# A change to a kernel

A Trainium2 kernel in raw Bass. Each change is traced through the code before it is run; then its result is given, and at the end why.

## The inputs

From the reference program:

~~~python
kernel_name = 'mk_adaln_ffn_d2_seqx_r8_970bf7'
~~~

The reference program's inputs, by name, type and shape:

~~~text
x: float32 [2, 512, 128]
cond_1024: float32 [2, 128]
itok_BxS_2_50255: int32 [2, 512]
L0_cond_weight: float32 [128, 128]
L0_ffn_w1: float32 [512, 128]
L0_ffn_conv_w: float32 [512, 1, 3]
L0_ffn_conv_b: float32 [512]
L0_ffn_w2: float32 [128, 512]
L1_cond_time_maa_k: float32 [128]
L1_cond_time_maa_r: float32 [128]
L1_cond_w_recept: float32 [128, 128]
L1_cond_w_key: float32 [16, 128, 256]
L1_cond_w_value: float32 [16, 256, 128]
L1_ffn_gamma_x: float32 [128]
L1_ffn_gamma_slot: float32 [128]
L1_ffn_slot_embeds: float32 [8, 64, 128]
L1_ffn_w1: float32 [128, 512]
L1_ffn_w2: float32 [512, 128]
~~~

## The kernel

This version passes the check below. Parts that the changes do not touch are left out, as marked.

~~~python
import concourse.bass as bass
from concourse import mybir
from contextlib import ExitStack
def adaln_ffn_depth2_kernel(
    nc: bass.Bass,
    x: bass.AP,
    cond: bass.AP,
    token_ids: bass.AP,
    l0_cond_w: bass.AP,
    l0_w1: bass.AP,
    l0_conv_w: bass.AP,
    l0_conv_b: bass.AP,
# ... lines 13 to 24 left out
):
# ... lines 26 to 31 left out
    X = mybir.AxisListType.X
    P = 128
    B, S, D = x.shape
    H = l0_w1.shape[0]
    E, _, F = w_key.shape
    NS = slot_embeds.shape[0] * slot_embeds.shape[1]
# ... lines 38 to 40 left out
    T = N // P
    TB = S // P
    HC = H // P
    FC = F // P
    JS = NS // P
# ... lines 46 to 51 left out
    NCH = B * HC
# ... lines 53 to 56 left out
    MAGIC = 12582912.0
# ... lines 58 to 61 left out
    with ctx:
        def sb(name, shape, dt=fp32):
            return ctx.enter_context(nc.sbuf_tensor(name, shape, dt))
        def sem(name):
            return ctx.enter_context(nc.semaphore(name))
        x_sb = sb("x_sb", [P, T, D])
        w0 = sb("w0", [P, D])
# ... lines 69 to 74 stand in the diff
        vcols = sb("vcols", [P, HC + 4])
        cb = vcols[:, 0:HC]
        mk, mr, gx, gs = (vcols[:, HC + n:HC + n + 1] for n in range(4))
        ids = sb("ids", [T, P], i32)
        wr = sb("wr", [P, D])
# ... lines 80 to 84 left out
        ident = sb("ident", [P, P])
        ones = sb("ones", [P, P])
# ... lines 87 to 91 left out
        magic = sb("magic", [P, 2])
        neghalf = sb("neghalf", [P, TB])
        ys = sb("ys", [P, 2, B])
        w0sq = sb("w0sq", [P, D])
        dcol = sb("dcol", [P, 2, B])
        ddiag = sb("ddiag", [P, B, P])
        dvec = sb("dvec", [P, B, D])
        xTs = sb("xTs", [P, B, S])
        x1 = sb("x1", [P, T, D])
        xqf = sb("xqf", [P, T, D])
        xqh = sb("xqh", [P, B, S], fp32r)
        xql = sb("xql", [P, B, S], fp32r)
        stat = sb("stat", [P, 12, T])
        beta = sb("beta", [P, 8])
        w1t = sb("w1t", [P, HC, D])
        w2t = sb("w2t", [P, H])
        wq1T = sb("wq1T", [P, H], fp32r)
        wq2T = sb("wq2T", [P, HC, D], bf16)
        conv = sb("conv", [P, 2, S])
# ... lines 111 to 115 left out
        idf = sb("idf", [T, P])
        ecol = sb("ecol", [P, T])
# ... lines 118 to 122 left out
        NP = 4
# ... lines 124 to 133 left out
        hrel = conv
        hsq = sb("hsq", [P, NQ, QUAD, FC, C])
        eoh = perm[:, 0, :]
        eol = perm[:, 1, :]
        gate = sb("gate", [P, B, S])
# ... lines 139 to 144 stand in the diff
        seT = w2t
        seTh = wq1T
        seTl = sb("seTl", [P, NS], fp32r)
        rowsum = sb("rowsum", [P, 3, NL])
        prob = hsq[:, :, :, :, :].rearrange("p q a c n -> p (q a c n)")[:, 0:3 * S].rearrange("p (r n) -> p r n", r=3)
        dispP = wkey[:, :, :].rearrange("p e f -> p (e f)").rearrange("p (b i n) -> p b i n", b=B, i=TB)
# ... lines 151 to 156 left out
        def bank(k):
            return ps[:, 512 * k:512 * k + 512]
        x_in = [sem(f"x_in{b}") for b in range(B)]
        w0_in = sem("w0_in")
        w1_in = sem("w1_in")
# ... lines 162 to 168 left out
        conv_in = sem("conv_in")
# ... lines 170 to 174 left out
        const_ready = sem("const_ready")
        mod_ops = sem("mod_ops")
        dsum_ready = sem("dsum_ready")
        zTl_ready = sem("zTl_ready")
# ... lines 179 to 184 left out
        dcol_ready = sem("dcol_ready")
        dvec_ready = sem("dvec_ready")
        xT0_ready = sem("xT0_ready")
        xTs_ready = sem("xTs_ready")
        modl_ready = sem("modl_ready")
        x1_ready = sem("x1_ready")
        wabs_ready = sem("wabs_ready")
        wsum_ready = sem("wsum_ready")
        beta_ready = sem("beta_ready")
        w1t_ready = sem("w1t_ready")
        w2t_ready = sem("w2t_ready")
        w1T_ready = sem("w1T_ready")
        w2T_ready = sem("w2T_ready")
# ... lines 198 to 203 stand in the diff
        xqh_ready = sem("xqh_ready")
        xql_ready = sem("xql_ready")
        h_ready = sem("h_ready")
        centre_ready = sem("centre_ready")
        taps_done = sem("taps_done")
        g_ready = sem("g_ready")
# ... lines 210 to 227 left out
        id_ops = sem("id_ops")
        ecolT_ready = sem("ecolT_ready")
        ecol_ready = sem("ecol_ready")
# ... lines 231 to 257 left out
        z_ready = sem("z_ready")
# ... lines 259 to 263 left out
        zT_ready = sem("zT_ready")
# ... lines 265 to 270 left out
        dispP_ready = sem("dispP_ready")
        combP_ready = sem("combP_ready")
        slots_ready = sem("slots_ready")
        slotsT_ready = sem("slotsT_ready")
# ... lines 275 to 279 left out
        res_ready = sem("res_ready")
        stored = sem("stored")
        NCONST = 12
# ... lines 283 to 307 stand in the diff
        def is_dispatch(u):
            return u % (JS + TB) < JS
        def n_dispatch(u):
            return JS * (u // (JS + TB)) + min(u % (JS + TB) + 1, JS)
# ... lines 312 to 315 left out
        def _(sp):
# ... lines 317 to 319 left out
            sp.dma_start(w1_sb[:, :, :], l0_w1.rearrange("(c p) d -> p c d", p=P)).then_inc(w1_in, 16)
            sp.dma_start(w2_sb[:, :], l0_w2).then_inc(w2_in, 16)
# ... lines 322 to 333 left out
        def _(pool):
            pool.memset(ones[:, :], 1.0).then_inc(const_ready, 1)
            pool.memset(ident[:, :], 0.0).then_inc(const_ready, 1)
            pool.memset(upper[:, :], 1.0).then_inc(const_ready, 1)
            pool.wait_ge(const_ready, 3)
# ... lines 339 to 350 left out
            pool.iota(iota_s[:, :], pattern=[[1, N]], base=0, channel_multiplier=0,
                      allow_small_or_imprecise_dtypes=True).then_inc(const_ready, 1)
            pool.wait_ge(dcol_ready, 1)
            pool.wait_ge(const_ready, 10)
            pool.tensor_tensor(dcol[:, 1, :], dcol[:, 0, :], neghalf[:, 0:B], ALU.pow).then_inc(drms_ready, 1)
            pool.wait_ge(slot_ready, 1)
            pool.wait_ge(const_ready, NCONST)
            pool.tensor_tensor(diag[:, :, :], ident[:, :].unsqueeze(1).to_broadcast([P, T, P]),
                               route[:, 3, :].unsqueeze(2).to_broadcast([P, T, P]), ALU.mult).then_inc(diag_ready, 1)
# ... lines 360 to 363 left out
            pool.tensor_tensor(rowsum[:, 2, 0:JS], stat[:, 10, 0:JS], neghalf[:, 0:JS], ALU.pow).then_inc(serms, 1)
# ... lines 365 to 368 left out
            for b in range(B):
                c = slice(TB * b, TB * b + TB)
                pool.wait_ge(zsum_ready, TB * (b + 1))
                pool.tensor_scalar(stat[:, 8, c], stat[:, 0, c], 1e-24, None, ALU.max).then_inc(zclip_ready, 1)
                pool.wait_ge(zclip_ready, b + 1)
                pool.tensor_tensor(stat[:, 9, c], stat[:, 8, c], neghalf[:, :], ALU.pow).then_inc(zrms_ready, 1)
        @block.scalar
        def _(act):
# ... lines 377 to 379 left out
            act.dma_start(cw[:, :, :], l0_conv_w.rearrange("(c p) o k -> p c (o k)", p=P)).then_inc(conv_in, 16)
            act.dma_start(vrows[0:HC, :], l0_conv_b.rearrange("(c p) -> c p", p=P)).then_inc(vec_in, 16)
            for n, v in enumerate((maa_k, maa_r, gamma_x, gamma_slot)):
                act.dma_start(vrows[HC + n:HC + n + 1, :], v.rearrange("(o p) -> o p", o=1)).then_inc(vec_in, 16)
# ... lines 384 to 389 stand in the diff
            act.wait_ge(drow_ready, 1)
# ... lines 391 to 396 stand in the diff
                act.wait_ge(xqT_ready, b + 1)
                act.activation(xqh[:, b, :], bank(b), ACT.Copy).then_inc(xqh_ready, 1)
            act.wait_ge(w2T_ready, 1)
            act.activation(wq2T[:, :, :], bank(6).rearrange("p (c d) -> p c d", c=HC), ACT.Identity,
                           bias=magic[:, 1:2]).then_inc(wq2_ready, 1)
            def slot_rows(half):
                act.wait_ge(row_ready, half + 1)
                act.activation(slotrow[:, HALF * half:HALF * half + HALF], bank(7), ACT.Copy)\
                    .then_inc(slotrow_ready, 1)
            def centre_tap(k):
# ... lines 407 to 421 stand in the diff
                if t >= 2:
                    act.wait_ge(hqT_ready, t - 1)
                act.activation(hr2[:, t % 2, :], tail_bank("G", t), ACT.Identity, bias=magic[:, 0:1],
                               scale=stat[:, 5, t:t + 1]).then_inc(hround_ready, 1)
            def take_hidden(t):
# ... lines 427 to 429 left out
                act.activation(hq[:, t % 2, :, :], tail_bank("Q", t).rearrange("p (c n) -> p c n", c=HC),
                               ACT.Identity, bias=magic[:, 1:2]).then_inc(hq_ready, 1)
# ... lines 432 to 435 left out
            def take_xk_hi(t):
                act.wait_ge(xkT_ready, t + 1)
                if t >= 2:
                    act.wait_ge(disp_added, t - 1)
                act.activation(xkh[:, t % 2, :], tail_bank("K", t)[:, 0:P], ACT.Copy).then_inc(xkh_ready, 1)
# ... lines 441 to 445 left out
                    slot_rows(k - 1)
            for s in range(STEPS):
# ... lines 448 to 464 stand in the diff
            act.activation(wrT[:, :], bank(3)[:, 0:D], ACT.Copy).then_inc(wrTs_ready, 1)
            for q in range(NQ):
# ... lines 467 to 471 left out
            act.wait_ge(gam_ready, 2)
            act.activation(seT[:, :], bank(2), ACT.Copy, scale=beta[:, 3:4]).then_inc(seT_ready, 1)
# ... lines 474 to 479 stand in the diff
            def z_squares(b):
                act.wait_ge(zT_ready, b + 1)
                for i in range(TB):
                    t = TB * b + i
                    act.activation(zsq[:, b, P * i:P * i + P], bank(6 + b)[:, P * i:P * i + P], ACT.Square,
                                   accum_out=stat[:, 0, t:t + 1]).then_inc(zsum_ready, 1)
            def take_zn_hi(b):
# ... lines 487 to 495 stand in the diff
                    act.wait_ge(probT_ready, u - 2)
                act.activation(prob[:, u % 3, :], bank(u % 4), ACT.Exp, bias=rowsum[:, 0, u:u + 1],
                               accum_out=rowsum[:, 1, u:u + 1]).then_inc(exp_ready, 1)
            def take_dispP(u):
                b, j = u // (JS + TB), u % (JS + TB)
                act.wait_ge(probT_ready, u + 1)
# ... lines 502 to 507 stand in the diff
                    take_dispP(u - 2)
            for b in range(B):
# ... lines 510 to 514 left out
        def _(dve):
            dve.wait_ge(condT_ready, 1)
            dve.tensor_copy(condT[:, :], bank(6)[:, 0:B]).then_inc(mod_ops, 1)
            dve.wait_ge(mod_ops, 1)
            dve.tensor_scalar(ys[:, 0, :], condT[:, :], IN_SCALE, None, ALU.mult).then_inc(mod_ops, 1)
            dve.wait_ge(mod_ops, 2)
            dve.tensor_tensor(ys[:, 1, :], ys[:, 0, :], ys[:, 0, :], ALU.mult).then_inc(mod_ops, 1)
            dve.wait_ge(w0_in, 16)
            dve.tensor_tensor(w0sq[:, :], w0[:, :], w0[:, :], ALU.mult).then_inc(mod_ops, 1)
            dve.wait_ge(ids_in, 16)
# ... lines 525 to 609 stand in the diff
            dve.wait_ge(se_in, 16)
            for j in range(JS):
                dve.scalar_tensor_tensor(sen[:, j, :], se[:, j, :], 1.0, se[:, j, :], ALU.mult, ALU.mult,
                                         accum_out=stat[:, 11, j:j + 1]).then_inc(sestat, 1) if j == JS - 1 else \
                    dve.scalar_tensor_tensor(sen[:, j, :], se[:, j, :], 1.0, se[:, j, :], ALU.mult, ALU.mult,
                                             accum_out=stat[:, 11, j:j + 1])
            dve.wait_ge(sestat, 1)
            dve.tensor_scalar(stat[:, 10, 0:JS], stat[:, 11, 0:JS], 1e-24, None, ALU.max).then_inc(sestat, 1)
            dve.tensor_copy(xT[:, :, 0:1], condT[:, :].unsqueeze(2)).then_inc(edge_ready, 1)
# ... lines 619 to 634 stand in the diff
                    dve.wait_ge(gT_ready, t + 1)
                    dve.tensor_reduce(stat[:, 4, t:t + 1], tail_bank("G", t), X, ALU.max,
                                      apply_absolute_value=True).then_inc(hstat, 1)
                elif part == 1:
                    dve.wait_ge(hstat, 4 * t + 1)
                    dve.tensor_scalar(stat[:, 7, t:t + 1], stat[:, 4, t:t + 1], 1e-5, 1.0 / 127.0,
                                      ALU.max, ALU.mult).then_inc(hstat, 1)
                else:
                    dve.wait_ge(hstat, 4 * t + 2)
                    dve.reciprocal(stat[:, 5, t:t + 1], stat[:, 7, t:t + 1]).then_inc(hstat, 1)
                    dve.tensor_scalar(stat[:, 6, t:t + 1], stat[:, 7, t:t + 1], beta[:, 5:6], None, ALU.mult)\
                        .then_inc(hstat, 1)
            def one_hot(t):
                dve.wait_ge(const_ready, NCONST)
                dve.wait_ge(disp_added, t - NP + 1)
                dve.tensor_scalar(perm[:, t % NP, :], iota_s[:, :], route[:, 3, t:t + 1], None, ALU.is_equal)\
                    .then_inc(perm_late, 1)
            def residual(t):
                dve.wait_ge(o_ready, t + 1)
                dve.wait_ge(hstat, 4 * t + 4)
                dve.scalar_tensor_tensor(xn[:, t, :], tail_bank("O", t)[:, 0:D], stat[:, 6, t:t + 1], x_sb[:, t, :],
                                         ALU.mult, ALU.add).then_inc(xn_ready, 1)
            def token_shift(q):
# ... lines 658 to 664 left out
                dve.tensor_tensor(dx[:, :], xT[:, b, o:o + 2 * P], cur, ALU.subtract).then_inc(dx_ready, 1)
# ... lines 666 to 672 left out
            def take_xk_lo(t):
                dve.wait_ge(xkh_ready, t + 1)
                dve.tensor_tensor(xkl[:, t % 2, :], tail_bank("K", t)[:, 0:P], xkh[:, t % 2, :], ALU.subtract)\
                    .then_inc(xkl_ready, 1)
            for k in range(HC):
                outer_tap(k, True)
# ... lines 679 to 705 stand in the diff
                        dve.tensor_scalar(sen[:, j, :], se[:, j, :], rowsum[:, 2, j:j + 1], None, ALU.mult)\
                            .then_inc(sen_ready, 1)
            dve.wait_ge(disp_added, T)
            dve.tensor_copy(dispT[:, HALF:N], bank(1)).then_inc(dispV_ready, 1)
            for q in range(NQ):
                dve.wait_ge(hrel_ready, q + 1)
                dve.tensor_tensor(hsq[:, q, :, :, :].rearrange("p a c n -> p (a c n)"), hrel[:, q % 2, :],
                                  bank(4 + q), ALU.mult).then_inc(hsq_ready, 1)
# ... lines 714 to 716 left out
            dve.tensor_tensor(seTl[:, :], seT[:, :], seTh[:, :], ALU.subtract).then_inc(seT_halves, 1)
            for hf in range(NH):
# ... lines 719 to 729 stand in the diff
                                      stat[:, 9, t:t + 1], None, ALU.mult).then_inc(zn_ready, 1)
# ... lines 731 to 742 stand in the diff
                        .then_inc(max_ready, 1)
                if 1 <= u <= NL:
                    v = u - 1
                    dve.wait_ge(exp_ready, v + 1)
                    dve.reciprocal(rowsum[:, 2, v:v + 1], rowsum[:, 1, v:v + 1]).then_inc(den_ready, 1)
                    if is_dispatch(v):
                        dve.wait_ge(den_ready, v + 1)
                        dve.tensor_scalar(prob[:, v % 3, :], prob[:, v % 3, :], rowsum[:, 2, v:v + 1], None,
                                          ALU.mult).then_inc(prob_ready, 1)
                if u >= 2 and not is_dispatch(u - 2):
                    b, i = (u - 2) // (JS + TB), (u - 2) % (JS + TB) - JS
# ... lines 754 to 760 stand in the diff
                dve.wait_ge(down_ready, b + 1)
                dve.tensor_copy(proc[:, b, :, :], bank(6).rearrange("p (j d) -> p j d", j=JS)).then_inc(proc_ready, 1)
                for i in range(TB):
                    t = TB * b + i
                    u = (JS + TB) * b + JS + i
                    dve.wait_ge(mix_ready, t + 1)
                    dve.wait_ge(den_ready, u + 1)
                    dve.scalar_tensor_tensor(res[:, t, :], mix_bank(t), rowsum[:, 2, u:u + 1],
                                             xn[:, t, :], ALU.mult, ALU.add).then_inc(res_ready, 1)
        @block.tensor
        def _(pe):
            mm = nc.tensor.matmul
            turn = nc.tensor.transpose
            pe.wait_ge(const_ready, 6)
            pe.wait_ge(cond_in, 16)
            turn(bank(6)[:, 0:B], crows[:, :], ident[0:B, 0:B]).then_inc(condT_ready, 1)
            for b in range(B):
                pe.wait_ge(x_in[b], 16)
# ... lines 779 to 790 stand in the diff
                    pe.wait_ge(mod_ops, 5)
                for i in range(TB):
# ... lines 793 to 801 stand in the diff
            mm(cnt, upper[:, :], oh, start=True, stop=False)
            for k in range(1, T):
                last = mm(cnt[:, E * k:T * E], onesb[:, :], oh[:, 0:(T - k) * E], start=False, stop=(k == T - 1))
# ... lines 805 to 823 stand in the diff
                last = turn(bank(6)[:, P * c:P * c + P], w2t[:, P * c:P * c + P], ident[:, :])
            last.then_inc(w2T_ready, 1)
            def slot_rows(half):
# ... lines 827 to 829 left out
                mm(bank(7), ones[:, :], diag[:, TB * half:TB * half + TB, :].rearrange("p t n -> p (t n)"),
                   start=True, stop=True).then_inc(row_ready, 1)
            def hidden(k):
                b, c = k // HC, k % HC
# ... lines 834 to 845 stand in the diff
                pe.wait_ge(g_ready, HC * (b + 1))
                if t == 0:
                    pe.wait_ge(slotrow_ready, NH)
                    pe.wait_ge(vcols_ready, 1)
                wait_tail_bank(pe, "G", t)
                for c in range(HC):
                    last = turn(tail_bank("G", t)[:, P * c:P * c + P], g[:, b, c, P * i:P * i + P], ident[:, :])
                last.then_inc(gT_ready, 1)
# ... lines 854 to 872 left out
            def turn_xk(t):
                pe.wait_ge(xk_ready, t // 2 + 1)
                wait_tail_bank(pe, "K", t)
                turn(tail_bank("K", t)[:, 0:P], xk[:, (t // 2) % 2, P * (t % 2):P * (t % 2) + P], ident[:, :])\
                    .then_inc(xkT_ready, 1)
            def dispatch(t):
                pe.wait_ge(perm_ready if t < NP else perm_late, t % NP + 1)
# ... lines 880 to 883 left out
                for half in range(NH):
                    pm = perm[:, t % NP, HALF * half:HALF * half + HALF]
                    last = mm(bank(half), xkl[:, t % 2, :], pm, start=False, stop=(t == T - 1))
                last.then_inc(disp_added, 1)
            for k in range(HC):
# ... lines 889 to 899 stand in the diff
                    down0(s - 2)
# ... lines 901 to 908 stand in the diff
            pe.wait_ge(taps_done, 2 * NCH)
            for j in range(JS):
                last = turn(bank(2)[:, P * j:P * j + P], sen[:, j, :], ident[:, :])
            last.then_inc(senT_ready, 1)
            pe.wait_ge(wr_in, 16)
            turn(bank(3)[:, 0:D], wr[:, :], ident[:, :]).then_inc(wrT_ready, 1)
# ... lines 915 to 931 left out
            for b in range(B):
                mm(bank(b), wrT[:, :], xr[:, b, :], start=True, stop=True).then_inc(rlog_ready, 1)
            pe.wait_ge(val_in, 16)
            pe.wait_ge(seT_ready, 1)
            for j in range(J):
                for a in range(EPT):
                    e = EPT * j + a
                    pe.wait_ge(hsq_ready, e // QUAD + 1)
                    eo = bank(2 + j // TB)[C * a:C * a + C, D * (j % TB):D * (j % TB) + D]
                    for c in range(FC):
                        last = mm(eo, hsq[:, e // QUAD, e % QUAD, c, :], wval[:, e, c, :],
                                  start=(c == 0), stop=(c == FC - 1))
                if j % TB == TB - 1:
# ... lines 945 to 963 stand in the diff
                    last = turn(bank(6 + b)[:, P * i:P * i + P], zn[:, TB * b + i, :], ident[:, :])
                last.then_inc(znT_ready, 1)
            def logits(u):
                b, k = u // (JS + TB), u % (JS + TB)
                pe.wait_ge(zTl_ready, b + 1)
# ... lines 969 to 979 left out
                mm(bank(u % 4), wl, mh, start=False, stop=True).then_inc(logit_ready, 1)
            def turn_prob(u):
# ... lines 982 to 984 left out
                if u >= 2:
                    if is_dispatch(u - 2):
                        pe.wait_ge(dispP_ready, n_dispatch(u - 2))
                    else:
                        pe.wait_ge(combP_ready, n_combine(u - 2))
# ... lines 990 to 1004 stand in the diff
                    n = KF * b + k
                    if n >= 4:
                        pe.wait_ge(hT_ready, n - 3)
                    mm(bank(n % 4), v1[:, P * k:P * k + P], slotsT[:, b, :], start=True, stop=True)\
                        .then_inc(up_ready, 1)
            def down1(b):
                pe.wait_ge(hT_ready, KF * (b + 1))
                if b == 0:
                    pe.wait_ge(slotsT_ready, B)
# ... lines 1014 to 1020 left out
            def combine(b):
                pe.wait_ge(proc_ready, b + 1)
                pe.wait_ge(combP_ready, TB * (b + 1))
                for i in range(TB):
                    t = TB * b + i
                    if t >= 3:
                        pe.wait_ge(res_ready, t - 2)
                    for j in range(JS):
                        last = mm(mix_bank(t), combP[:, b, j, P * i:P * i + P], proc[:, b, j, :],
# ... lines 1030 to 1046 stand in the diff
            down1(1)
            combine(1)
_INS = ['x', 'cond_1024', 'itok_BxS_2_50255', 'L0_cond_weight', 'L0_ffn_w1', 'L0_ffn_conv_w', 'L0_ffn_conv_b',
# ... lines 1050 to 1052 left out
def kernel(**inputs):
# ... lines 1054 to 1059 left out
    for name in _INS:
        a = _np.ascontiguousarray(inputs[name])
        arrays[f"in_{name}_dram"] = a
        args.append(nc.dram_tensor(f"in_{name}_dram", a.shape, _mybir.dt.from_np(a.dtype), kind="ExternalInput").ap())
    for i, (shape, dtype) in enumerate(_OUTS):
        dt = _mybir.dt.from_np(_np.dtype(dtype))
        args.append(nc.dram_tensor(f"out_{i}_dram", shape, dt, kind="ExternalOutput").ap())
# ... lines 1067 to 1070 left out
~~~

## The check

Each version is built for the chip and then run in the instruction-level simulator with its race detector on. The run must end, and the outputs must be finite and agree with the reference within bounds. A version can fail by a data race, a semaphore race, a deadlock, NaN or inf, wrong values, a read of memory that it has not written, or a refusal by the build. The simulator fills memory that was never written with NaN and refuses most reads of bytes that still belong to an earlier tile.

## Change 1, to the kernel above

~~~diff
--- before.py
+++ after.py
@@ -69,6 +69,8 @@
         w1_sb = sb("w1_sb", [P, HC, D])
         w2_sb = sb("w2_sb", [P, H])
         cw = sb("cw", [P, HC, 3])
+        cwb = sb("cwb", [P, HC, 3])
+        spare = sb("spare", [P, 2])
         crows = sb("crows", [B, P])
         condT = sb("condT", [P, B])
         vrows = sb("vrows", [HC + 4, P])
@@ -139,6 +141,7 @@
         zraw = x1[:, :, :].rearrange("p t d -> p (t d)")
         zn = xqf
         zsq = xTs
+        conv4 = [conv[:, 0, :], conv[:, 1, :], xTs[:, 0, :], xTs[:, 1, :]]
         zTh = xqh
         zTl = xql
         sen = w1t
@@ -198,6 +201,9 @@
         wq1_ready = sem("wq1_ready")
         wq2_ready = sem("wq2_ready")
         xstat = sem("xstat")
+        xround_act = sem("xround_act")
+        cwb_ready = sem("cwb_ready")
+        table_in = sem("table_in")
         xround = sem("xround")
         xq_ready = sem("xq_ready")
         xqT_ready = sem("xqT_ready")
@@ -283,25 +289,30 @@
         def lag_of_pair(s):
             return (s - 4) // 2 if s >= 4 and s % 2 == 0 and (s - 4) // 2 < PAIRS else None
         STEPS = T + 6
+        def h_bank(k):
+            return bank((2, 3, 0, 1)[k % 4])
         TURNS = []
         for step in range(STEPS):
-            if step < T:
-                TURNS.append(("G", step))
+            if 0 <= step - 5 < T:
+                TURNS.append(("K", step - 5))
             if 0 <= step - 1 < T:
                 TURNS.append(("Q", step - 1))
             if 0 <= step - 2 < T:
                 TURNS.append(("O", step - 2))
             if lag_of_pair(step) is not None:
                 TURNS.append(("N", lag_of_pair(step)))
-            if 0 <= step - 5 < T:
-                TURNS.append(("K", step - 5))
+            if step < T:
+                TURNS.append(("G", step))
         EMPTIED = {"G": hround_ready, "Q": hq_ready, "O": xn_ready, "N": xT_ready, "K": xkl_ready}
+        FOUR = TURNS.index(("G", 4))
+        RING = [4 + n % 4 if n < FOUR else (2, 3, 4, 5, 6, 7)[(n - FOUR) % 6] for n in range(len(TURNS))]
         def tail_bank(kind, n):
-            return bank(4 + TURNS.index((kind, n)) % 4)
+            return bank(RING[TURNS.index((kind, n))])
         def wait_tail_bank(pe, kind, n):
             at = TURNS.index((kind, n))
-            if at >= 4:
-                before, m = TURNS[at - 4]
+            earlier = [m for m in range(at) if RING[m] == RING[at]]
+            if earlier:
+                before, m = TURNS[earlier[-1]]
                 pe.wait_ge(EMPTIED[before], m + 1)
         def mix_bank(t):
             return bank((4, 5, 7)[t % 3])[:, 0:D]
@@ -384,6 +395,8 @@
             act.dma_start(wr[:, :], w_recept).then_inc(wr_in, 16)
             act.dma_start(se[:, :, :], slot_embeds.rearrange("e t d -> (e t) d").rearrange("(j p) d -> p j d", p=P))\
                 .then_inc(se_in, 16)
+            act.wait_ge(const_ready, 1)
+            act.activation(spare[:, 0:1], ones[:, 0:1], ACT.Silu).then_inc(table_in, 1)
             act.wait_ge(xT0_ready, 1)
             act.wait_ge(mod_ops, 2)
             act.activation(xTs[:, 0, :], bank(0), ACT.Copy, scale=ys[:, 0, 0:1]).then_inc(xTs_ready, 1)
@@ -391,6 +404,10 @@
             act.activation(dvec[:, :, :].rearrange("p b d -> p (b d)"), bank(2)[:, 0:B * D], ACT.Copy)\
                 .then_inc(dvec_ready, 1)
             act.wait_ge(const_ready, 9)
+            for t in range(TB, T):
+                act.wait_ge(xstat, 6)
+                act.activation(xqf[:, t, :], x1[:, t, :], ACT.Identity, bias=magic[:, 0:1],
+                               scale=stat[:, 2, t:t + 1]).then_inc(xround_act, 1)
             act.wait_ge(w1T_ready, 1)
             act.activation(wq1T[:, :], bank(5), ACT.Identity, bias=magic[:, 1:2]).then_inc(wq1_ready, 1)
             for b in range(B):
@@ -407,15 +424,15 @@
                 c = k % HC
                 act.wait_ge(h_ready, k + 1)
                 if k == 0:
-                    act.wait_ge(conv_in, 16)
                     act.wait_ge(vcols_ready, 1)
-                if k >= 2:
-                    act.wait_ge(g_ready, k - 1)
-                act.activation(conv[:, k % 2, :], bank(2 + k % 2), ACT.Identity, bias=cb[:, c:c + 1],
-                               scale=cw[:, c, 1:2]).then_inc(centre_ready, 1)
+                    act.wait_ge(cwb_ready, 1)
+                if k >= 4:
+                    act.wait_ge(g_ready, k - 3)
+                act.activation(conv4[k % 4], h_bank(k), ACT.Identity, bias=cb[:, c:c + 1],
+                               scale=cwb[:, c, 1:2]).then_inc(centre_ready, 1)
             def silu(k):
                 act.wait_ge(taps_done, 2 * (k + 1))
-                act.activation(g[:, k // HC, k % HC, :], conv[:, k % 2, :], ACT.Silu).then_inc(g_ready, 1)
+                act.activation(g[:, k // HC, k % HC, :], conv4[k % 4], ACT.Silu).then_inc(g_ready, 1)
             def round_hidden(t):
                 act.wait_ge(gT_ready, t + 1)
                 act.wait_ge(hstat, 4 * t + 3)
@@ -448,17 +465,17 @@
                 k = HC + s
                 if k < NCH:
                     centre_tap(k)
+                if 0 <= s - 5 < T:
+                    take_xk_hi(s - 5)
                 if k <= NCH:
                     silu(k - 1)
-                if s < T:
-                    round_hidden(s)
                 if 0 <= s - 1 < T:
                     take_hidden(s - 1)
                 q = lag_of_pair(s)
                 if q is not None:
                     take_xT(q)
-                if 0 <= s - 5 < T:
-                    take_xk_hi(s - 5)
+                if s < T:
+                    round_hidden(s)
             act.wait_ge(disp_added, T)
             act.activation(dispT[:, 0:HALF], bank(0), ACT.Copy).then_inc(dispA_ready, 1)
             act.wait_ge(wrT_ready, 1)
@@ -474,6 +491,7 @@
             for b in range(B):
                 act.wait_ge(rlog_ready, b + 1)
                 act.activation(gate[:, b, :], bank(b), ACT.Sigmoid).then_inc(gate_ready, 1)
+            act.activation(spare[:, 1:2], ones[:, 0:1], ACT.Exp).then_inc(table_in, 1)
             for hf in range(NH):
                 act.wait_ge(eo_ready, hf + 1)
                 act.activation(eoh[:, HALF * hf:HALF * hf + HALF], bank(2 + hf), ACT.Copy).then_inc(eoh_ready, 1)
@@ -487,9 +505,8 @@
                 act.wait_ge(znT_ready, b + 1)
                 act.activation(zTh[:, b, :], bank(6 + b), ACT.Copy).then_inc(zTh_ready, 1)
             z_squares(0)
+            take_zn_hi(0)
             z_squares(1)
-            take_zn_hi(0)
-            take_zn_hi(1)
             def exponent(u):
                 act.wait_ge(max_ready, u + 1)
                 if u >= 3:
@@ -502,6 +519,8 @@
                 act.activation(dispP[:, b, :, P * j:P * j + P], bank(4 + u % 2).rearrange("p (i n) -> p i n", i=TB),
                                ACT.Copy).then_inc(dispP_ready, 1)
             for u in range(NL + 2):
+                if u == 3:
+                    take_zn_hi(1)
                 if u < NL:
                     exponent(u)
                 if u >= 2 and is_dispatch(u - 2):
@@ -525,85 +544,104 @@
             dve.tensor_scalar(idi[:, 0, :], ids[:, :], E - 1, None, ALU.bitwise_and).then_inc(id_ops, 1)
             dve.wait_ge(id_ops, 1)
             dve.tensor_scalar(idi[:, 1, :], idi[:, 0, :], float(HASH), None, ALU.mult).then_inc(id_ops, 1)
+            dve.wait_ge(dsum_ready, 1)
+            dve.tensor_scalar(dcol[:, 0, :], bank(5)[:, 0:B], 1e-8, None, ALU.add).then_inc(dcol_ready, 1)
             dve.wait_ge(id_ops, 2)
             dve.tensor_scalar(idi[:, 2, :], idi[:, 1, :], E - 1, None, ALU.bitwise_and).then_inc(id_ops, 1)
+            dve.wait_ge(xT0_ready, 2)
+            dve.tensor_scalar(xTs[:, 1, :], bank(1), ys[:, 0, 1:2], None, ALU.mult).then_inc(mod_ops, 1)
             dve.wait_ge(id_ops, 3)
             dve.tensor_copy(idf[:, :], idi[:, 2, :]).then_inc(id_ops, 1)
-            dve.wait_ge(dsum_ready, 1)
-            dve.tensor_scalar(dcol[:, 0, :], bank(5)[:, 0:B], 1e-8, None, ALU.add).then_inc(dcol_ready, 1)
-            dve.wait_ge(xT0_ready, 2)
-            dve.tensor_scalar(xTs[:, 1, :], bank(1), ys[:, 0, 1:2], None, ALU.mult).then_inc(mod_ops, 1)
             dve.wait_ge(const_ready, 7)
-            dve.wait_ge(ecolT_ready, 1)
-            dve.tensor_copy(ecol[:, :], bank(7)[:, 0:T]).then_inc(ecol_ready, 1)
             dve.wait_ge(drms_ready, 1)
             for b in range(B):
                 dve.tensor_scalar(ddiag[:, b, :], ident[:, :], dcol[:, 1, b:b + 1], None, ALU.mult)\
                     .then_inc(ddiag_ready, 1)
+            dve.wait_ge(w1_in, 16)
+            dve.tensor_reduce(beta[:, 0:1], w1_sb[:, :, :].rearrange("p c d -> p (c d)"), X, ALU.add,
+                              apply_absolute_value=True).then_inc(wabs_ready, 1)
+            dve.wait_ge(ecolT_ready, 1)
+            dve.tensor_copy(ecol[:, :], bank(7)[:, 0:T]).then_inc(ecol_ready, 1)
             dve.wait_ge(ecol_ready, 1)
             dve.tensor_tensor(onehot[:, :, :], ecol[:, :].unsqueeze(2).to_broadcast([P, T, E]),
                               iota_e[:, :].unsqueeze(1).to_broadcast([P, T, E]), ALU.is_equal)\
                 .then_inc(onehot_ready, 1)
-            dve.wait_ge(w1_in, 16)
-            dve.tensor_reduce(beta[:, 0:1], w1_sb[:, :, :].rearrange("p c d -> p (c d)"), X, ALU.add,
-                              apply_absolute_value=True).then_inc(wabs_ready, 1)
             dve.wait_ge(w2_in, 16)
             dve.tensor_reduce(beta[:, 1:2], w2_sb[:, :], X, ALU.add, apply_absolute_value=True)\
                 .then_inc(wabs_ready, 1)
+            def demodulate(b):
+                c = slice(TB * b, TB * b + TB)
+                dve.wait_ge(modl_ready, b + 1)
+                dve.wait_ge(dvec_ready, 1)
+                dve.tensor_tensor(x1[:, c, :], bank(3 + b).rearrange("p (t d) -> p t d", t=TB),
+                                  dvec[:, b, :].unsqueeze(1).to_broadcast([P, TB, D]), ALU.mult)\
+                    .then_inc(x1_ready, 1)
+                dve.wait_ge(x1_ready, b + 1)
+                dve.tensor_reduce(stat[:, 0, c], x1[:, c, :], X, ALU.max, apply_absolute_value=True)\
+                    .then_inc(xstat, 1)
+            def scale_of(b, part):
+                c = slice(TB * b, TB * b + TB)
+                if part == 0:
+                    dve.wait_ge(xstat, 3 * b + 1)
+                    dve.tensor_scalar(stat[:, 1, c], stat[:, 0, c], 1e-5, 1.0 / 127.0, ALU.max, ALU.mult)\
+                        .then_inc(xstat, 1)
+                else:
+                    dve.wait_ge(xstat, 3 * b + 2)
+                    dve.reciprocal(stat[:, 2, c], stat[:, 1, c]).then_inc(xstat, 1)
+            def rescale(b):
+                for t in range(TB * b, TB * b + TB):
+                    if b == 0:
+                        dve.wait_ge(xround, t + 1)
+                    else:
+                        dve.wait_ge(xround_act, t - TB + 1)
+                    dve.tensor_scalar(xqf[:, t, :], xqf[:, t, :], MAGIC, stat[:, 1, t:t + 1],
+                                      ALU.subtract, ALU.mult).then_inc(xq_ready, 1)
+            def take_xq_lo(b):
+                dve.wait_ge(xqh_ready, b + 1)
+                dve.tensor_tensor(xql[:, b, :], bank(b), xqh[:, b, :], ALU.subtract).then_inc(xql_ready, 1)
+            demodulate(0)
             dve.wait_ge(count_ready, 1)
             dve.tensor_tensor(picked[:, :, :], bank(7)[:, P:2 * P].rearrange("p (t e) -> p t e", t=T),
                               onehot[:, :, :], ALU.mult).then_inc(route_ops, 1)
+            scale_of(0, 0)
             dve.wait_ge(route_ops, 1)
             dve.tensor_reduce(route[:, 0, :], picked[:, :, :], X, ALU.add).then_inc(route_ops, 1)
+            scale_of(0, 1)
+            dve.wait_ge(xstat, 3)
+            for t in range(TB):
+                dve.tensor_scalar(xqf[:, t, :], x1[:, t, :], stat[:, 2, t:t + 1], MAGIC, ALU.mult, ALU.add)\
+                    .then_inc(xround, 1)
             dve.wait_ge(route_ops, 2)
             dve.tensor_scalar(route[:, 1, :], route[:, 0, :], float(C), NOWHERE, ALU.is_gt, ALU.mult)\
                 .then_inc(route_ops, 1)
             dve.scalar_tensor_tensor(route[:, 2, :], ecol[:, :], float(C), route[:, 0, :], ALU.mult, ALU.add)\
                 .then_inc(route_ops, 1)
+            dve.wait_ge(wsum_ready, 1)
+            dve.tensor_scalar(beta[:, 4:6], bank(6)[:, 0:2], 1.0 / (H * D), 1e-5, ALU.mult, ALU.max)\
+                .then_inc(beta_ready, 1)
+            rescale(0)
             dve.wait_ge(route_ops, 4)
             dve.scalar_tensor_tensor(route[:, 3, :], route[:, 1, :], -1.0, route[:, 2, :], ALU.add, ALU.add)\
                 .then_inc(slot_ready, 1)
-            dve.wait_ge(wsum_ready, 1)
-            dve.tensor_scalar(beta[:, 4:6], bank(6)[:, 0:2], 1.0 / (H * D), 1e-5, ALU.mult, ALU.max)\
-                .then_inc(beta_ready, 1)
             dve.wait_ge(beta_ready, 1)
             dve.reciprocal(beta[:, 6:8], beta[:, 4:6]).then_inc(beta_ready, 1)
+            dve.wait_ge(conv_in, 16)
+            dve.tensor_scalar(cwb[:, :, :], cw[:, :, :], beta[:, 4:5], None, ALU.mult).then_inc(cwb_ready, 1)
             dve.wait_ge(beta_ready, 2)
             w1f = w1_sb[:, :, :].rearrange("p c d -> p (c d)")
             w1tf = w1t[:, :, :].rearrange("p c d -> p (c d)")
             dve.tensor_scalar(w1tf, w1f, beta[:, 6:7], 1.0, ALU.mult, ALU.min).then_inc(w1t_ready, 1)
+            dve.tensor_scalar(w2t[:, :], w2_sb[:, :], beta[:, 7:8], 1.0, ALU.mult, ALU.min).then_inc(w2t_ready, 1)
             dve.wait_ge(w1t_ready, 1)
             dve.tensor_scalar(w1tf, w1tf, -1.0, MAGIC, ALU.max, ALU.add).then_inc(w1t_ready, 1)
-            dve.tensor_scalar(w2t[:, :], w2_sb[:, :], beta[:, 7:8], 1.0, ALU.mult, ALU.min).then_inc(w2t_ready, 1)
+            demodulate(1)
             dve.wait_ge(w2t_ready, 1)
             dve.tensor_scalar(w2t[:, :], w2t[:, :], -1.0, MAGIC, ALU.max, ALU.add).then_inc(w2t_ready, 1)
-            for b in range(B):
-                t0 = TB * b
-                dve.wait_ge(modl_ready, b + 1)
-                dve.wait_ge(dvec_ready, 1)
-                dve.tensor_tensor(x1[:, t0:t0 + TB, :], bank(3 + b).rearrange("p (t d) -> p t d", t=TB),
-                                  dvec[:, b, :].unsqueeze(1).to_broadcast([P, TB, D]), ALU.mult)\
-                    .then_inc(x1_ready, 1)
-                dve.wait_ge(x1_ready, b + 1)
-                c = slice(t0, t0 + TB)
-                dve.tensor_reduce(stat[:, 0, c], x1[:, c, :], X, ALU.max, apply_absolute_value=True)\
-                    .then_inc(xstat, 1)
-                dve.wait_ge(xstat, 4 * b + 1)
-                dve.tensor_scalar(stat[:, 1, c], stat[:, 0, c], 1e-5, 1.0 / 127.0, ALU.max, ALU.mult)\
-                    .then_inc(xstat, 1)
-                dve.wait_ge(xstat, 4 * b + 2)
-                dve.reciprocal(stat[:, 2, c], stat[:, 1, c]).then_inc(xstat, 1)
-                dve.tensor_scalar(stat[:, 3, c], stat[:, 1, c], beta[:, 4:5], None, ALU.mult).then_inc(xstat, 1)
-                dve.wait_ge(xstat, 4 * b + 4)
-                for t in range(t0, t0 + TB):
-                    dve.tensor_scalar(xqf[:, t, :], x1[:, t, :], stat[:, 2, t:t + 1], MAGIC, ALU.mult, ALU.add)\
-                        .then_inc(xround, 1)
-                for t in range(t0, t0 + TB):
-                    dve.wait_ge(xround, t + 1)
-                    dve.tensor_scalar(xqf[:, t, :], xqf[:, t, :], MAGIC, stat[:, 3, t:t + 1],
-                                      ALU.subtract, ALU.mult).then_inc(xq_ready, 1)
-                dve.wait_ge(xqh_ready, b + 1)
-                dve.tensor_tensor(xql[:, b, :], bank(b), xqh[:, b, :], ALU.subtract).then_inc(xql_ready, 1)
+            scale_of(1, 0)
+            scale_of(1, 1)
+            take_xq_lo(0)
+            rescale(1)
+            take_xq_lo(1)
             dve.wait_ge(vecT_ready, 1)
             dve.tensor_copy(vcols[:, :], bank(4)[:, 0:HC + 4]).then_inc(vcols_ready, 1)
             dve.wait_ge(vcols_ready, 1)
@@ -619,16 +657,14 @@
             dve.tensor_scalar(beta[:, 2:3], gx[:, :], float(D) ** 0.5, None, ALU.mult).then_inc(gam_ready, 1)
             dve.tensor_scalar(beta[:, 3:4], gs[:, :], gx[:, :], float(D), ALU.mult, ALU.mult).then_inc(gam_ready, 1)
             def outer_tap(k, first):
-                c = k % HC
-                h = bank(2 + k % 2)
-                cv = conv[:, k % 2, :]
+                c, h, cv = k % HC, h_bank(k), conv4[k % 4]
                 if first:
                     dve.wait_ge(centre_ready, k + 1)
-                    dve.scalar_tensor_tensor(cv[:, 1:S], h[:, 0:S - 1], cw[:, c, 0:1], cv[:, 1:S],
+                    dve.scalar_tensor_tensor(cv[:, 1:S], h[:, 0:S - 1], cwb[:, c, 0:1], cv[:, 1:S],
                                              ALU.mult, ALU.add).then_inc(taps_done, 1)
                 else:
                     dve.wait_ge(taps_done, 2 * k + 1)
-                    dve.scalar_tensor_tensor(cv[:, 0:S - 1], h[:, 1:S], cw[:, c, 2:3], cv[:, 0:S - 1],
+                    dve.scalar_tensor_tensor(cv[:, 0:S - 1], h[:, 1:S], cwb[:, c, 2:3], cv[:, 0:S - 1],
                                              ALU.mult, ALU.add).then_inc(taps_done, 1)
             def hidden_scale(t, part):
                 if part == 0:
@@ -679,27 +715,25 @@
                 outer_tap(k, False)
             for s in range(STEPS):
                 k = HC + s
+                if k < NCH:
+                    outer_tap(k, True)
+                if 0 <= s - 7 < T - NP:
+                    one_hot(s - 7 + NP)
+                if 0 <= s - 5 < T:
+                    take_xk_lo(s - 5)
                 if s < T:
                     hidden_scale(s, 0)
                 if k < NCH:
-                    outer_tap(k, True)
+                    outer_tap(k, False)
                 if s < T:
                     hidden_scale(s, 1)
-                if k < NCH:
-                    outer_tap(k, False)
-                elif 0 <= s - 2 < T:
+                if 0 <= s - 2 < T:
                     residual(s - 2)
                 if s < T:
                     hidden_scale(s, 2)
-                if k < NCH and s >= 2:
-                    residual(s - 2)
                 q = lag_of_pair(s)
                 if q is not None:
                     token_shift(q)
-                if 0 <= s - 5 < T:
-                    take_xk_lo(s - 5)
-                if 0 <= s - 7 < T - NP:
-                    one_hot(s - 7 + NP)
                 if s == 4:
                     dve.wait_ge(serms, 1)
                     for j in range(JS):
@@ -719,11 +753,11 @@
                 dve.wait_ge(eoh_ready, hf + 1)
                 hs = slice(HALF * hf, HALF * hf + HALF)
                 dve.tensor_tensor(eol[:, hs], bank(2 + hf), eoh[:, hs], ALU.subtract).then_inc(eol_ready, 1)
-            for b in range(B):
+            def gated(b):
                 dve.wait_ge(y_ready, b + 1)
                 dve.wait_ge(gate_ready, b + 1)
                 dve.tensor_tensor(zraw[:, S * b:S * b + S], bank(4 + b), gate[:, b, :], ALU.mult).then_inc(z_ready, 1)
-            for b in range(B):
+            def normalise(b):
                 dve.wait_ge(zrms_ready, b + 1)
                 for t in range(TB * b, TB * b + TB):
                     dve.tensor_scalar(zn[:, t, :], bank(6 + b)[:, P * (t % TB):P * (t % TB) + P],
@@ -731,12 +765,18 @@
             def take_zn_lo(b):
                 dve.wait_ge(zTh_ready, b + 1)
                 dve.tensor_tensor(zTl[:, b, :], bank(6 + b), zTh[:, b, :], ALU.subtract).then_inc(zTl_ready, 1)
+            gated(0)
+            normalise(0)
+            gated(1)
             take_zn_lo(0)
-            take_zn_lo(1)
             def take_slots(b):
                 dve.wait_ge(slots_ready, b + 1)
                 dve.tensor_scalar(slotsT[:, b, :], bank(6), beta[:, 2:3], None, ALU.mult).then_inc(slotsT_ready, 1)
             for u in range(NL + 2):
+                if u == 2:
+                    normalise(1)
+                if u == 4:
+                    take_zn_lo(1)
                 if u < NL:
                     dve.wait_ge(logit_ready, u + 1)
                     dve.tensor_reduce(rowsum[:, 0, u:u + 1], bank(u % 4), X, ALU.max, negate=True)\
@@ -754,7 +794,7 @@
                     dve.wait_ge(probT_ready, u - 1)
                     dve.tensor_copy(combP[:, b, :, P * i:P * i + P],
                                     bank(4 + u % 2).rearrange("p (j n) -> p j n", j=JS)).then_inc(combP_ready, 1)
-                if u == JS + TB:
+                if u == JS + TB + TB:
                     take_slots(0)
             take_slots(1)
             for b in range(B):
@@ -779,12 +819,9 @@
                 for i in range(TB):
                     last = turn(bank(b)[:, P * i:P * i + P], x_sb[:, TB * b + i, :], ident[:, :])
                 last.then_inc(xT0_ready, 1)
-                if b == 0:
-                    pe.wait_ge(mod_ops, 4)
-                    mm(bank(5)[:, 0:B], w0sq[:, :], ys[:, 1, :], start=True, stop=True).then_inc(dsum_ready, 1)
-                    pe.wait_ge(id_ops, 4)
-                    turn(bank(7)[:, 0:T], idf[:, :], ident[0:T, 0:T]).then_inc(ecolT_ready, 1)
-            for b in range(B):
+            pe.wait_ge(mod_ops, 4)
+            mm(bank(5)[:, 0:B], w0sq[:, :], ys[:, 1, :], start=True, stop=True).then_inc(dsum_ready, 1)
+            def modulated(b):
                 if b == 0:
                     pe.wait_ge(xTs_ready, 1)
                 else:
@@ -793,9 +830,13 @@
                     last = mm(bank(3 + b)[:, D * i:D * i + D], xTs[:, b, P * i:P * i + P], w0[:, :],
                               start=True, stop=True)
                 last.then_inc(modl_ready, 1)
+            modulated(0)
+            pe.wait_ge(id_ops, 4)
+            turn(bank(7)[:, 0:T], idf[:, :], ident[0:T, 0:T]).then_inc(ecolT_ready, 1)
             pe.wait_ge(ddiag_ready, B)
             mm(bank(2)[:, 0:B * D], ones[:, :], ddiag[:, :, :].rearrange("p b n -> p (b n)"),
                start=True, stop=True).then_inc(drow_ready, 1)
+            modulated(1)
             pe.wait_ge(onehot_ready, 1)
             cnt = bank(7)[:, P:2 * P]
             oh = onehot[:, :, :].rearrange("p t e -> p (t e)")
@@ -805,19 +846,18 @@
             last.then_inc(count_ready, 1)
             pe.wait_ge(wabs_ready, 2)
             mm(bank(6)[:, 0:2], ones[:, :], beta[:, 0:2], start=True, stop=True).then_inc(wsum_ready, 1)
-            pe.wait_ge(w1t_ready, 2)
-            for c in range(HC):
-                last = turn(bank(5)[:, P * c:P * c + P], w1t[:, c, :], ident[:, :])
-            last.then_inc(w1T_ready, 1)
             def turn_xq(b):
                 pe.wait_ge(xq_ready, TB * (b + 1))
                 for i in range(TB):
                     last = turn(bank(b)[:, P * i:P * i + P], xqf[:, TB * b + i, :], ident[:, :])
                 last.then_inc(xqT_ready, 1)
             turn_xq(0)
+            pe.wait_ge(w1t_ready, 2)
+            for c in range(HC):
+                last = turn(bank(5)[:, P * c:P * c + P], w1t[:, c, :], ident[:, :])
+            last.then_inc(w1T_ready, 1)
             turn_xq(1)
             pe.wait_ge(vec_in, 16 * 5)
-            pe.wait_ge(x1_ready, B)
             turn(bank(4)[:, 0:HC + 4], vrows[:, :], ident[0:HC + 4, 0:HC + 4]).then_inc(vecT_ready, 1)
             pe.wait_ge(w2t_ready, 2)
             for c in range(HC):
@@ -834,12 +874,12 @@
                 if k == 0:
                     pe.wait_ge(wq1_ready, 1)
                     pe.wait_ge(dvec_ready, 1)
-                    pe.wait_ge(x1_ready, B)
-                pe.wait_ge(xql_ready, b + 1)
-                if k >= 2:
-                    pe.wait_ge(taps_done, 2 * (k - 1))
-                mm(bank(2 + k % 2), wq1T[:, P * c:P * c + P], xqh[:, b, :], start=True, stop=False)
-                mm(bank(2 + k % 2), wq1T[:, P * c:P * c + P], xql[:, b, :], start=False, stop=True)\
+                    pe.wait_ge(x1_ready, 1)
+                pe.wait_ge(xql_ready, B if k in (2, 3) else b + 1)
+                if k >= 4:
+                    pe.wait_ge(taps_done, 2 * (k - 3))
+                mm(h_bank(k), wq1T[:, P * c:P * c + P], xqh[:, b, :], start=True, stop=False)
+                mm(h_bank(k), wq1T[:, P * c:P * c + P], xql[:, b, :], start=False, stop=True)\
                     .then_inc(h_ready, 1)
             def turn_g(t):
                 b, i = t // TB, t % TB
@@ -889,11 +929,12 @@
                 hidden(k)
                 if k in (1, 2):
                     slot_rows(k - 1)
+            hidden(HC)
             for s in range(STEPS):
-                if HC + s < NCH:
-                    hidden(HC + s)
-                if s < T:
-                    turn_g(s)
+                if HC + 1 + s < NCH:
+                    hidden(HC + 1 + s)
+                if 0 <= s - 5 < T:
+                    turn_xk(s - 5)
                 if 0 <= s - 1 < T:
                     turn_hq(s - 1)
                 if 0 <= s - 2 < T:
@@ -901,8 +942,8 @@
                 q = lag_of_pair(s)
                 if q is not None:
                     turn_xn(q)
-                if 0 <= s - 5 < T:
-                    turn_xk(s - 5)
+                if s < T:
+                    turn_g(s)
                 if 0 <= s - 6 < T:
                     dispatch(s - 6)
             pe.wait_ge(sen_ready, JS)
@@ -945,19 +986,21 @@
                     last.then_inc(eo_ready, 1)
             pe.wait_ge(permT_ready, J)
             pe.wait_ge(hsq_ready, NQ)
+            def turn_zraw(b):
+                pe.wait_ge(z_ready, b + 1)
+                for i in range(TB):
+                    o = S * b + P * i
+                    last = turn(bank(6 + b)[:, P * i:P * i + P], zraw[:, o:o + P], ident[:, :])
+                last.then_inc(zT_ready, 1)
             for b in range(B):
                 for j in range(J):
                     pe.wait_ge(eol_ready, j // TB + 1)
                     w = permT[:, j, S * b:S * b + S]
                     mm(bank(4 + b), eoh[:, D * j:D * j + D], w, start=(j == 0), stop=False)
                     last = mm(bank(4 + b), eol[:, D * j:D * j + D], w, start=False, stop=(j == J - 1))
+                    if b == 1 and j == 2:
+                        turn_zraw(0)
                 last.then_inc(y_ready, 1)
-            for b in range(B):
-                pe.wait_ge(z_ready, b + 1)
-                for i in range(TB):
-                    o = S * b + P * i
-                    last = turn(bank(6 + b)[:, P * i:P * i + P], zraw[:, o:o + P], ident[:, :])
-                last.then_inc(zT_ready, 1)
             def turn_z(b):
                 pe.wait_ge(zn_ready, TB * (b + 1))
                 for i in range(TB):
@@ -990,15 +1033,16 @@
                 for i in range(4):
                     last = turn(bank(4 + u % 2)[:, P * i:P * i + P], prob[:, u % 3, P * i:P * i + P], ident[:, :])
                 last.then_inc(probT_ready, 1)
-            def slots(b):
-                pe.wait_ge(dispP_ready, JS * (b + 1))
-                if b == 0:
-                    pe.wait_ge(zTl_ready, B)
-                else:
-                    pe.wait_ge(slotsT_ready, b)
-                for i in range(TB):
-                    last = mm(bank(6), zn[:, TB * b + i, :], dispP[:, b, i, :], start=(i == 0), stop=(i == TB - 1))
-                last.then_inc(slots_ready, 1)
+            def slots(b, i):
+                if i == 0:
+                    pe.wait_ge(dispP_ready, JS * (b + 1))
+                    if b == 0:
+                        pe.wait_ge(zTl_ready, B)
+                    else:
+                        pe.wait_ge(slotsT_ready, b)
+                last = mm(bank(6), zn[:, TB * b + i, :], dispP[:, b, i, :], start=(i == 0), stop=(i == TB - 1))
+                if i == TB - 1:
+                    last.then_inc(slots_ready, 1)
             def up1(b):
                 pe.wait_ge(slotsT_ready, b + 1)
                 for k in range(KF):
@@ -1030,17 +1074,20 @@
                                   start=(j == 0), stop=(j == JS - 1))
                     last.then_inc(mix_ready, 1)
             turn_z(0)
-            turn_z(1)
+            turn_zraw(1)
             pe.wait_ge(v_in, 32)
             for u in range(NL + 2):
                 if u < NL:
                     logits(u)
                 if u >= 2:
                     turn_prob(u - 2)
-                if u == JS + TB - 1:
-                    slots(0)
+                if u == 2:
+                    turn_z(1)
+                if JS + TB <= u < JS + TB + TB:
+                    slots(0, u - JS - TB)
             up1(0)
-            slots(1)
+            for i in range(TB):
+                slots(1, i)
             up1(1)
             down1(0)
             combine(0)
~~~

### Trace

1. The hunks, in the diff's order.
 - New SBUF `cwb`, `spare`.
 - Alias `conv4` over `conv` and `xTs`; new semaphores `xround_act`, `cwb_ready`, `table_in`.
 - `h_bank` uses banks 2,3,0,1; `TURNS` reordered; `RING` uses 4 banks, then 6 from `("G", 4)`.
 - ACT: table warm-ups into `spare`, rounding of `xqf` for t=4..7, `centre_tap`/`silu` on four buffers, step order, `take_zn_hi` moved.
 - DVE: the prologue is split into `demodulate`, `scale_of`, `rescale`, `take_xq_lo`; step order; `gated`/`normalise` interleaved; `take_slots(0)` at u=12.
 - PE: `modulated`, `turn_xq`, w1 turns moved; `hidden` one step ahead; `turn_zraw(0)` inside the y chain; `slots(b, i)` spread over u=8..11.

2. Sizes. B=2, TB=4, S=512, T=8. Whole-bank uses of w1T and seT give HC=4 and JS=4, so NCH=8, NL=16, STEPS=14. The new SBUF is 56 bytes of payload per partition, small growth.

3. `spare`. ACT waits `const_ready` 1. The first printed Pool increment is the memset of `ones`, whose column is read. Part of the Pool constants is left out, but every printed increment is Pool's, and ones comes first. Each `spare` column is written once and never read.

4. `xstat`. `demodulate(0)` gives 1; `scale_of(0,·)` waits 1 and 2 and reaches 3; the DVE rounding waits 3. `demodulate(1)` gives 4; `scale_of(1,·)` waits `3 * b + 1` = 4, then 5, and reaches 6. ACT waits 6, so `x1` and `stat[:, 2, 4:8]` are complete. ACT computes scale*x+MAGIC from `magic[:, 0:1]`, as `round_hidden` does; a single rounding may only move a near-tie. `rescale(1)` waits `xround_act` 1..4. `xround` now ends at 4, and `rescale(0)` waits 1..4.

5. Does ACT's wait for `xstat` 6 close a cycle? ACT stands before `wq1T` and `xqh`. Before 6, DVE needs `dvec_ready` (ACT, already done), `modl_ready`, `count_ready` and `wsum_ready`. PE reaches these through `xTs_ready`, `id_ops` 4, `ddiag_ready`, `mod_ops` 5, `onehot_ready` and `wabs_ready` 2. None needs a later ACT instruction. `take_xq_lo(0)` comes after 6, and `w1t_ready` 2 precedes `demodulate(1)`. No cycle.

6. Scales. The old factor `stat3 = stat1*beta4` is now `stat1` in `xqf` and `beta4` in `cwb`, applied to the centre tap and both outer taps. The bias is outside the factor, so the value is the same. DVE writes `cwb` after `conv_in` 16 and `beta_ready` 1; ACT waits `cwb_ready`; the outer taps wait `centre_ready`. No printed reader of `stat[:, 3]` remains.

7. Prologue banks. Bank 4: the `x1_ready, B` wait before the `vrows` turn is gone. Can it overwrite `modulated(1)`? `turn_xq(1)` waits `xq_ready` 8, which DVE produces after it read bank 4; closed. Bank 5: dsum is read before `w1t_ready`. Banks 2,3 for `hidden(0)` and `hidden(1)`: `dvec_ready` and `x1_ready` 1. Banks 0,1 for `hidden(2)` and `hidden(3)`: `xql_ready` B, after ACT's and DVE's reads of both. `hidden(4)` waits `taps_done` 2, `hidden(7)` waits 8: the previous owner's taps each time.

8. `conv4`. `centre_tap(2)` writes `xTs[:, 0, :]`, which `modulated(0)` read. It waits `h_ready` 3, from a later matmul; the Trainium skill (TensorE) says that matmuls complete in program order. `centre_tap(3)` is alike with `modulated(1)`. `centre_tap(4)` waits `g_ready` 1, `centre_tap(7)` waits 4, so the previous silu has read. `zsq` in `xTs` is written long after the last silu.

9. The ring by hand: G0(4), Q0(5), G1(6), Q1(7), O0(4), G2(5), Q2(6), O1(7), G3(4), Q3(5), O2(6), N0(7); G4 is n=12, bank 2; K0(3), Q4(4), O3(5), G5(6), K1(7), Q5(2), O4(3), N1(4), G6(5), K2(6), Q6(7), O5(2), G7(3), K3(4), Q7(5), O6(6), N2(7), K4(2), O7(3), K5(4), N3(5), K6(6), K7(7). The PE call order matches `TURNS`.
 Is bank 2 or 3 still hidden data at G4? `turn_g(4)` waits `g_ready` 8; `silu(7)` waits `taps_done` 16, so banks 0–3 are free, also for `dispatch(0)` at step 6. Bank 6 still holding w2T at G1? `g_ready` 4 comes from silus after the `wq2T` activation on ACT's FIFO. Bank 5 is covered by `wq1_ready`, 4 by `vcols_ready`, 7 by `slotrow_ready`.

10. Can a ring wait hang? Every predecessor is emptied in an earlier step: O4(3) at step 6 needs `take_xk_lo(0)` of step 5; N1(4) needs `take_hidden(4)` of step 5; O6(6) at step 8 needs `take_xk_lo(2)` of step 7; G7(3) needs `residual(4)` of step 6. No wait needs its own step.

11. Steps across engines. s=0: PE `turn_g(0)` needs `silu(3)`; ACT first does `centre_tap(4)` with `h_ready` 5, and `hidden(4)` is issued before the loop. s=4: `turn_g(4)` needs `silu(7)`, whose taps ended at DVE s=3. s=7: `one_hot(4)` waits `disp_added` 1, from `dispatch(0)` at PE step 6, which needs `take_xk_lo(0)` from step 5. `take_xk_hi(2)` at s=7 also waits `disp_added` 1. The two outer taps stay in order, so `2 * k + 1` stays exact although `hidden_scale(s, 0)` stands between; at s=3 that one waits `turn_g(3)`, which needs only `g_ready` 4.

12. Ring leftovers. senT takes bank 2, last K4; wrT takes bank 3, last O7. The line where `dispatch` waits on `xkl` is left out. `one_hot(7)`, `residual(7)` and `take_xk_lo(4)` precede `take_xk_lo(7)` on DVE, and a dispatch reads `xkl[:, t % 2, :]`, whose producer it must follow in the passing code too. Nothing printed contradicts this.

13. z stage. PE finishes y0; DVE `gated(0)` gives `z_ready` 1; `turn_zraw(0)` runs after j=2 of b=1 into bank 6, while bank 5's chain is open. A transpose clears bits only in its own bank, so bank 5's sum is untouched. Bank 6's earlier users are covered by `permT_ready` J and `hsq_ready` NQ. `normalise(0)` waits `zrms_ready` 1, after four `zsum_ready`, so ACT and DVE do not meet in bank 6. `turn_z(0)` waits `zn_ready` 4; `turn_zraw(1)` waits `z_ready` 2, after y1. ACT's `take_zn_hi(0)` needs only `turn_z(0)`, issued first. No cycle.

14. Logits loop. u=2: DVE `normalise(1)` waits `zrms_ready` 2, fed by ACT `z_squares(1)` before its loop. PE `turn_prob(0)` needs DVE's u=1 work, then `turn_z(1)` needs `zn_ready` 8. ACT u=3 `take_zn_hi(1)` follows; DVE u=4 `take_zn_lo(1)`. `logits(8)` waits `zTl_ready` 2, met. `turn_prob(0)` and `turn_prob(1)` use banks 4,5, read by `gated`, covered by `z_ready` 2.

15. `slots(0, 0..3)` run at u=8..11 in bank 6 after `dispP_ready` 4 and `zTl_ready` 2; nothing else writes bank 6 between. The increment is at i=3. DVE takes it at u=12, after max(12), which PE's u=12 logits feed without `slotsT`. `slots(1, 0)` waits `slotsT_ready` 1, so bank 6 was read.

16. Weighing. No fault was found. The riskiest new access is ring bank 2 at G4 over hidden chunk 4, closed by `pe.wait_ge(g_ready, HC * (b + 1))`; next is `xTs` reused as conv buffer, closed by `h_ready`. The remaining risk lies in lines left out. The forecast is a pass.

Verdict before the run: it passes the check (chance of passing: 85 in 100).

### Result

The version passed the check.

## Why change 1 passed

A near version deadlocked:

~~~text
DeadlockException: Deadlock detected!
simulate(): machine quiescent with 21 timeline(s) still parked — deadlock:
  core 0 I-105: parked on SemWait { wait: SyncWait { sync_type: semaphore, id: 204, ant_name: Some("zsum_ready"), wait_mode: sem_ge_imm, wait_value: Some(4), wait_reg: None }, receive_overhead_ns: 35 }
  core 0 I-170: parked on SemWait { wait: SyncWait { sync_type: semaphore, id: 151, ant_name: Some("h_ready"), wait_mode: sem_ge_imm, wait_value: Some(5), wait_reg: None }, receive_overhead_ns: 4 }
[cut]
~~~

From that version to this one:

~~~diff
--- before.py
+++ after.py
@@ -930,5 +930,8 @@
                 if k in (1, 2):
                     slot_rows(k - 1)
+            hidden(HC)
             for s in range(STEPS):
+                if HC + 1 + s < NCH:
+                    hidden(HC + 1 + s)
                 if 0 <= s - 5 < T:
                     turn_xk(s - 5)
@@ -942,6 +945,4 @@
                 if s < T:
                     turn_g(s)
-                if HC + s < NCH:
-                    hidden(HC + s)
                 if 0 <= s - 6 < T:
                     dispatch(s - 6)
~~~

The easiest place to break is step s=0 of the tail loop. On ACT's in-order queue `centre_tap(4)` comes before `silu(3)`, and it parks on `act.wait_ge(h_ready, k + 1)`, which is `h_ready` 5. Only `hidden(4)` on PE gives that increment. `turn_g(0)` parks PE on `pe.wait_ge(g_ready, HC * (b + 1))`, which is `g_ready` 4, and that needs `silu(3)`. So `hidden(4)` must be issued before `turn_g(0)`.

In this version `hidden(HC)` stands before the loop, and `hidden(HC + 1 + s)` stands at the top of each step, ahead of `turn_g(s)`. The kernel before the change also called `hidden(HC + s)` first.

The near version called `hidden(HC + s)` after `turn_g(s)`. Its message shows I-170 parked on `h_ready` 5, which fits ACT's `centre_tap(4)`. The PE partner, parked on `g_ready` 4, is likely, as the cut message does not print it. I-105, parked on `zsum_ready` 4, fits Pool's `pool.wait_ge(zsum_ready, TB * (b + 1))` far downstream, a consequence only.

The deciding rule comes from the code's waits together with the strict FIFO queue of ScalarE in the Trainium skill (PSUM): a wait may not need an increment that its own engine's later work must enable.

On a chip. No chip run of this version is shown, and a pass in the simulator leaves that open.

The trace in hindsight. The forecast was right. Step 11 decided it: `turn_g(0)` needs `silu(3)`, ACT first takes `centre_tap(4)` with `h_ready` 5, and "`hidden(4)` is issued before the loop". The near version's deadlock is that cycle; step 16 ranked two bank and buffer reuses above it.

Step 11 has one false phrase: `turn_g(3)` "needs only `g_ready` 4". `("G", 3)` is entry 8 of `TURNS`, on bank 4 after `("O", 0)`, so it also waits `xn_ready` 1, given by `residual(0)` in DVE's step 2, before the step-3 wait.

Step 12 rested on left-out lines of `dispatch`; the pass shows they hold in the simulator. The near-tie in rounding of step 4 did not exceed the check's bounds.

To carry over. When a producer call is moved within a software-pipelined step across several in-order engines, take the first step and check that each wait ahead of it on its engine can be met without that call, following the other engine's queue order too.
